# A change to a kernel

A Trainium2 kernel in raw Bass. Each change is traced through the code before it is run; then its result is given, and at the end why.

## The inputs

From the reference program:

~~~python
kernel_name = 'mk_seq_preln_d1_jaxref_r8_1cd66c'
~~~

The reference program's inputs, by name, type and shape:

~~~text
L0_attn_x: float32 [16, 256, 128]
L0_attn_Wq: float32 [8, 128, 128]
L0_attn_bq: float32 [8, 128]
L0_attn_Wk: float32 [8, 128, 128]
L0_attn_bk: float32 [8, 128]
L0_attn_Wv: float32 [8, 128, 128]
L0_attn_bv: float32 [8, 128]
L0_attn_Wo: float32 [8, 128, 128]
L0_attn_bo: float32 [8, 128]
L0_attn_g1: float32 [8, 128]
L0_attn_be1: float32 [8, 128]
L0_attn_g2: float32 [8, 128]
L0_attn_be2: float32 [8, 128]
L0_attn_W1: float32 [8, 128, 512]
L0_attn_c1: float32 [8, 512]
L0_attn_W2: float32 [8, 512, 128]
L0_attn_c2: float32 [8, 128]
L0_attn_gf: float32 [128]
L0_attn_bef: float32 [128]
L0_ffn_gamma: float32 [128]
L0_ffn_beta: float32 [128]
L0_ffn_router_w: float32 [8, 128]
L0_ffn_W1: float32 [8, 128, 512]
L0_ffn_W2: float32 [8, 512, 128]
~~~

## The kernel

This version passes the check below. Parts that the changes do not touch are left out, as marked.

~~~python
from contextlib import ExitStack
import numpy as np
import concourse.bass as bass
from concourse import mybir
F32 = mybir.dt.float32
F32R = mybir.dt.float32r
ALU = mybir.AluOpType
ACT = mybir.ActivationFunctionType
AX = mybir.AxisListType
P = 128
LAYERS = 8
EXPERTS = 8
HEADS, HEAD = 16, 8
FF = 4
HALVES = 8
T = 4
N = T * P
SLOTS = HALVES // 2
QKV = 3 * P
NORMS = 4 + 3 * HALVES
EPS = 1e-5
DEN_EPS = 1e-6
INV_TEMP = 1.0 / 1.5
KVW = P + HEADS
VW = P + 2
C_GIN, C_BIN = 0, 8
C_G1, C_B1 = 16, 24
C_BQ = 32
C_C1 = 40
C_GAMMA, C_BETA = 72, 73
C_END = 74
ROWS = 8
R_GIN, R_BIN, R_BO = 0, 1, 2
R_G1, R_B1, R_C2 = 3, 4, 5
R_BK = 6
def wait(eng, sem, count):
    if not isinstance(count, int) or count > 0:
        eng.wait_ge(sem, count)
def wait_apart(eng, sem, count, passed):
    wait(eng, sem, count)
    if not isinstance(count, int):
        eng.sem_inc(passed, 1)
def upto(l, s, h, per=1, base=0):
    return l * (HALVES * per) + per * (2 * s + h + 1 + base)
def build(nc, x, rows, cols, wqkv, wo, w1, w2, router, out):
    ctx = ExitStack()
    with ctx:
        def sb(name, shape, dt=F32):
            return ctx.enter_context(nc.sbuf_tensor(name, shape, dt))
        def sem(name):
            return ctx.enter_context(nc.semaphore(name))
        bank = [ctx.enter_context(nc.psum_tensor("ps01", [P, 2, 512], F32)),
                ctx.enter_context(nc.psum_tensor("ps23", [P, 2, 512], F32)),
                ctx.enter_context(nc.psum_tensor("ps45", [P, 2, 512], F32)),
                ctx.enter_context(nc.psum_tensor("ps67", [P, 2, 512], F32))]
        def ps(b):
            return bank[b // 2][:, b % 2, :]
# ... lines 58 to 158 left out
        def first_norm(u):
            return hid[u % 2][:, u // 2, :].rearrange("p (t n) -> p t n", t=T)
        LAST = LAYERS - 1
        w1_set = [next_w1, this_w1]
        w2_set = [other_w2, this_w2]
        def final_set(k, u):
            return 4 + k * HALVES + u
        def token_major(x):
            return x[:, :].rearrange("p (t n) -> p t n", t=T)
        def outer_rows(u):
            return (ek[0][:, :, :], ek[1][:, :, :], token_major(eq[0]), token_major(eq[1]))[u % 4]
        def expert_rows(u):
            return (att[0][:, :, :], att[1][:, :, :], token_major(qt[0]), token_major(qt[1]))[u % 4]
        START_BANK = (4, 5, 6, 7, 6, 7, 4, 5)
        block = ctx.enter_context(nc.Block())
        @block.sync
        def _(sp):
            def load_raw(l):
                if not isinstance(l, int) or l > 0:
                    wait_apart(sp, qkv_scaled, l * 8, sp_passed)
                    wait_apart(sp, w1_scaled, l * 8, sp_passed)
                    wait_apart(sp, bias_mm, l * 8, sp_passed)
                sp.dma_start(raw_qkv[:, :], wqkv[bass.ds(l, 1)].rearrange("l p n -> (l p) n")).then_inc(raw_in, 16)
                sp.dma_start(raw_w1[:, :], w1[bass.ds(l, 1)].rearrange("l p n -> (l p) n")).then_inc(raw_in, 16)
            def set_qkv(l):
                wait_apart(sp, qkv_split, l * 8 + 8, sp_passed)
                wait_apart(sp, kvp_mm, upto(l, -1, 1), sp_passed)
                sp.dma_start(this_qkv[:, :, :].bitcast(F32), next_qkv[:, :, :].bitcast(F32)).then_inc(qkv_in, 16)
            def set_wo(l):
                wait_apart(sp, wo_mm, upto(l, -1, 1), sp_passed)
                sp.dma_start(this_wo[:, :], wo[bass.ds(l, 1)].rearrange("l p n -> (l p) n")).then_inc(wo_in, 16)
            def set_w1(l):
                wait_apart(sp, w1_split, l * 8 + 8, sp_passed)
                wait_apart(sp, w1_mm, upto(l, -1, 1, per=FF), sp_passed)
                sp.dma_start(this_w1[:, :, :].bitcast(F32), next_w1[:, :, :].bitcast(F32)).then_inc(w1_in, 16)
            def set_w2(l):
                wait_apart(sp, w2_mm, upto(l, -1, 1), sp_passed)
                sp.dma_start(this_w2[:, :, :],
                             w2[bass.ds(l, 1)].rearrange("l (c p) n -> (l p) c n", p=P)).then_inc(w2_in, 16)
            def load_rows(l):
                wait_apart(sp, rows_summed, l * 8, sp_passed)
                sp.dma_start(row[:, bass.ds(l, 1)].rearrange("p l r n -> p (l r n)"),
                             rows[bass.ds(l, 1)].rearrange("l n -> (l n)").partition_broadcast(P)).then_inc(row_in, 16)
# ... lines 202 to 221 left out
            with sp.Fori(1, LAST) as l:
                layer(l)
            layer(LAST, last=True)
            for e in range(EXPERTS):
                if e == 0:
# ... lines 227 to 243 left out
        def _(pool):
# ... lines 245 to 283 left out
            def split_qkv(l):
                wait_apart(pool, qkv_scaled, l * 8 + 8, pool_passed)
                wait_apart(pool, qkv_in, l * 16, pool_passed)
                g.tensor_scalar(next_qkv[:, 0, :], scaled_qkv[:, :], 1.0, 0.0, ALU.mult, ALU.add).then_inc(qkv_split, 4)
                wait_apart(pool, qkv_split, l * 8 + 4, pool_passed)
                g.tensor_tensor(next_qkv[:, 1, :], scaled_qkv[:, :], next_qkv[:, 0, :].bitcast(F32),
                                ALU.subtract).then_inc(qkv_split, 4)
            def scale_w1(l):
                wait_apart(pool, raw_in, l * 32 + 32, pool_passed)
                wait_apart(pool, w1_split, l * 8, pool_passed)
                g.tensor_copy(gain1[:, :], col[:, bass.ds(l + C_G1, 1)]).then_inc(gain1_done, 8)
                wait_apart(pool, gain1_done, l * 8 + 8, pool_passed)
                g.tensor_scalar(scaled_w1[:, :], raw_w1[:, :], gain1[:, :], 0.0,
                                ALU.mult, ALU.add).then_inc(w1_scaled, 8)
            def hi_w1(l):
                wait_apart(pool, w1_scaled, l * 8 + 8, pool_passed)
                wait_apart(pool, w1_in, l * 16, pool_passed)
                g.tensor_scalar(next_w1[:, 0, :], scaled_w1[:, :], 1.0, 0.0, ALU.mult, ALU.add).then_inc(w1_split, 4)
            def lo_w1(l):
                wait_apart(pool, w1_split, l * 8 + 4, pool_passed)
                g.tensor_tensor(next_w1[:, 1, :], scaled_w1[:, :], next_w1[:, 0, :].bitcast(F32),
                                ALU.subtract).then_inc(w1_split, 4)
# ... lines 306 to 314 left out
            def inv_std1(l, s, h):
                inv_std(h, mv1_done, var1_done, pow1_done, rstd1_done, upto(l, s, h), x1_done, upto(l, s - 1, h))
            def inv_std2(l, s, h):
                inv_std(2 + h, mv2_done, var2_done, pow2_done, rstd2_done, upto(l, s, h, base=8),
                        x2_done, upto(l, s - 1, h, base=8))
            def rows_of(kind, l):
                return row[:, bass.ds(l, 1), kind, :].to_broadcast([P, T, P])
# ... lines 322 to 328 left out
            def resid_f(l, s, h, lw):
                wait_apart(pool, x1_done, upto(l, s, h), pool_passed)
                wait_apart(pool, s2_done, upto(l, s - 1, h), pool_passed)
                g.tensor_tensor(res_f[h][:, :, :], s1[h][:, :, :], rows_of(R_G1, lw), ALU.mult).then_inc(resf_mul, 1)
                wait_apart(pool, resf_mul, upto(l, s, h), pool_passed)
                g.tensor_tensor(res_f[h][:, :, :], res_f[h][:, :, :], rows_of(R_B1, lw), ALU.add).then_inc(resf_done, 1)
            def resid_a(l, s, h, lw):
                scale_resid(l, s, h, lw)
                offset_resid(l, s, h, lw)
            def scale_resid(l, s, h, lw):
                u = (2 * s + h) % HALVES
                wait_apart(pool, x2_done, upto(l, s, h, base=8), pool_passed)
                wait_apart(pool, s1_done, upto(l, s, h), pool_passed)
                g.tensor_tensor(res_a[:, u], s2[h][:, :, :], rows_of(R_GIN, lw), ALU.mult).then_inc(resa_mul, 1)
            def offset_resid(l, s, h, lw):
                u = (2 * s + h) % HALVES
                wait_apart(pool, resa_mul, upto(l, s, h), pool_passed)
                g.tensor_tensor(res_a[:, u], res_a[:, u], rows_of(R_BIN, lw), ALU.add).then_inc(resa_done, 1)
            def prep_router():
# ... lines 348 to 355 left out
                g.tensor_scalar(boff[:, :], ones[:, :], col[:, C_BETA:C_BETA + 1], 0.0, ALU.mult, ALU.add).then_inc(r_prep, 1)
            def prep_expert(e, until_scaled=None):
                dst = w1_set[e % 2]
                if until_scaled is not False:
                    wait(pool, raw_in, 32 * LAYERS + 16 * (e + 1))
                    wait(pool, w1_split, LAYERS * 8)
                    wait(pool, e_split, 2 * e)
                    g.tensor_scalar(scaled_w1[:, :], raw_w1[:, :], col[:, C_GAMMA:C_GAMMA + 1], 0.0,
                                    ALU.mult, ALU.add).then_inc(e_scaled, 1)
                if until_scaled:
                    return
                wait(pool, e_scaled, e + 1)
                if e == 0:
                    wait(pool, w1_in, LAYERS * 16)
                elif e == 1:
                    wait(pool, w1_mm, upto(LAST, SLOTS - 1, 1, per=FF))
                else:
                    wait(pool, up_mm[e % 2], FF * HALVES * (e // 2))
                g.tensor_scalar(dst[:, 0, :], scaled_w1[:, :], 1.0, 0.0, ALU.mult, ALU.add).then_inc(e_split, 1)
                wait(pool, e_split, 2 * e + 1)
                g.tensor_tensor(dst[:, 1, :], scaled_w1[:, :], dst[:, 0, :].bitcast(F32),
                                ALU.subtract).then_inc(e_split, 1)
            def start(u):
                inv_std(2 + u, mv2_done, var2_done, pow2_done, rstd2_done, u + 1)
            def start_resid(u):
                pool.wait_ge(x2_done, u + 1)
                g.tensor_tensor(res_a[:, u], first_norm(u), rows_of(R_BIN, 0), ALU.add).then_inc(resa_done, 1)
            start(0)
            start(1)
            pool.wait_ge(col_in, 16)
            scale_qkv(0)
            split_qkv(0)
            start(2)
            start(3)
            scale_w1(0)
            for u in range(4, HALVES):
                start(u)
            hi_w1(0)
            lo_w1(0)
            sum_rows(0)
            wait(pool, rows_summed, 8)
            for u in range(HALVES):
                start_resid(u)
            def final_inv(k, u):
                i = final_set(k, u)
                pool.wait_ge(f_mv[k], u + 1)
                if k > 0:
                    g.tensor_scalar(shift[i][:, :], mv[i][:, :, 0], -1.0, 0.0, ALU.mult, ALU.add)
                g.tensor_scalar(var[i][:, :], mv[i][:, :, 1], 1.0, EPS, ALU.mult, ALU.add).then_inc(f_var[k], 1)
                pool.wait_ge(f_var[k], u + 1)
                g.tensor_tensor(rstd[i][:, :], var[i][:, :], neg_half[:, :],
                                ALU.pow).then_inc(f_pow[k] if k > 0 else f_rstd[k], 1)
                if k > 0:
                    pool.wait_ge(f_pow[k], u + 1)
                    g.tensor_tensor(shift[i][:, :], shift[i][:, :], rstd[i][:, :], ALU.mult).then_inc(f_rstd[k], 1)
            def offset_input(u):
                g.tensor_tensor(x_all[:, u], x_all[:, u], row[:, LAYERS, R_B1:R_B1 + 1, :].to_broadcast([P, T, P]),
                                ALU.add).then_inc(f_offset, 1)
            def slot(l, s, first, last):
                p1, p2 = not first or s >= 1, not first or s >= 2
                lw1 = l if s >= 1 else l - 1
                lw2 = l if s >= 2 else l - 1
                if p1:
                    inv_std1(l, s - 1, 0)
                    inv_std1(l, s - 1, 1)
                    resid_f(l, s - 1, 0, lw1)
                    resid_f(l, s - 1, 1, lw1)
                if s == 1:
                    if not last:
                        scale_qkv(l + 1)
                    else:
                        prep_router()
                elif s == 2:
                    if not last:
                        scale_w1(l + 1)
                    else:
                        prep_expert(0, until_scaled=True)
                elif s == 3 and not last:
                    lo_w1(l + 1)
                if p2:
                    inv_std2(l, s - 2, 0)
                    scale_resid(l, s - 2, 0, lw2 + 1)
                    inv_std2(l, s - 2, 1)
                    offset_resid(l, s - 2, 0, lw2 + 1)
                    resid_a(l, s - 2, 1, lw2 + 1)
                if s == 0:
                    sum_rows(l + 1)
                elif s == 1:
                    wait_apart(pool, rows_summed, l * 8 + 16, pool_passed)
                    if not last:
                        split_qkv(l + 1)
                elif s == 2:
                    if not last:
                        hi_w1(l + 1)
                    else:
                        prep_expert(0, until_scaled=False)
                if last and s >= 1:
                    offset_input(s - 1)
                if last and s == 3:
                    final_inv(0, 0)
                    final_inv(0, 1)
                    prep_expert(1, until_scaled=True)
            for s in range(SLOTS):
                slot(0, s, True, False)
            with pool.Fori(1, LAST) as l:
                for s in range(SLOTS):
                    slot(l, s, False, False)
            for s in range(SLOTS):
                slot(LAST, s, False, True)
            def start_output(u):
                pool.wait_ge(f_norm[1], u + 1)
                g.tensor_tensor(res_a[:, u], x_all[:, u], outer_rows(u), ALU.add).then_inc(acc_done, 1)
            inv_std1(LAST, 3, 0)
            inv_std1(LAST, 3, 1)
            final_inv(1, 0)
            resid_f(LAST, 3, 0, LAST)
            inv_std2(LAST, 2, 0)
            final_inv(2, 0)
            final_inv(1, 1)
            scale_resid(LAST, 2, 0, LAYERS)
            resid_f(LAST, 3, 1, LAST)
            prep_expert(1, until_scaled=False)
            final_inv(2, 1)
            final_inv(0, 2)
            inv_std2(LAST, 2, 1)
            offset_resid(LAST, 2, 0, LAYERS)
            resid_a(LAST, 2, 1, LAYERS)
            final_inv(1, 2)
            start_output(0)
            start_output(1)
            inv_std2(LAST, 3, 0)
            inv_std2(LAST, 3, 1)
            final_inv(2, 2)
            offset_input(3)
            final_inv(0, 3)
            resid_a(LAST, 3, 0, LAYERS)
            resid_a(LAST, 3, 1, LAYERS)
            start_output(2)
            for u in range(HALVES):
                if 1 <= u and u + 3 < HALVES:
                    offset_input(u + 3)
                    final_inv(0, u + 3)
                if u + 3 < HALVES:
                    final_inv(1, u + 3)
                    final_inv(2, u + 3)
                    start_output(u + 3)
                if u == 3:
                    prep_expert(2, until_scaled=True)
            prep_expert(2, until_scaled=False)
            for e in range(3, EXPERTS):
                prep_expert(e)
        @block.scalar
        def _(act):
            a = nc.scalar
            def load_table(func, column, loaded, count):
                wait(act, loaded, count)
                a.activation(warm[:, column:column + 1], ones[:, 0:1], func).then_inc(loaded, 1)
            def phi_q(l, s, h):
                if s == 0 and h == 0:
                    wait(act, bias_done, l * 8 + 8)
                wait(act, q_mm, upto(l, s, h))
                wait_apart(act, qt_done, upto(l, s - 1, h), act_passed)
                a.activation(eq[h][:, :], ps(3 * h), ACT.Relu, bias=bq_neg[:, bass.ds(l, 1)], scale=-1.0).then_inc(q_rel, 1)
                wait(act, q_rel, upto(l, s, h))
                a.activation(eq[h][:, :], eq[h][:, :], ACT.Exp, scale=-1.0).then_inc(q_exp, 1)
            def phi_k(l, s, h):
                wait(act, kt_done, upto(l, s, h))
                wait(act, k_done, upto(l, s - 1, h))
                a.activation(ek[h][:, :, :], kt[h][:, :, :], ACT.Relu, scale=-1.0).then_inc(k_rel, 1)
                wait(act, k_rel, upto(l, s, h))
                a.activation(ek[h][:, :, :], ek[h][:, :, :], ACT.Exp, scale=-1.0).then_inc(k_exp, 1)
            def split_x1(l, s, h):
                wait(act, t1_mm, upto(l, s, h))
                wait(act, w1_mm, upto(l, s - 1, h, per=FF))
                a.activation(x1_hi[h][:, :], ps(7 if h == 0 else 0), ACT.Copy).then_inc(x1_hi_done, 1)
            def gelu(l, s, h, lw):
                if isinstance(l, int) and l == 0:
                    wait(act, resa_done, HALVES)
                for c in range(FF):
                    if c == 0:
                        wait(act, w2_mm, upto(l, s - 1, h))
                    wait_apart(act, w1_mm, upto(l, s, h, per=FF) - (FF - 1 - c), act_passed)
                    a.activation(hid[h][:, c, :], ps(3 + h + c), ACT.Gelu,
                                 bias=col[:, bass.ds(lw * FF + (C_C1 + c), 1)]).then_inc(hid_done, 1)
            def copy_att(l, s, h):
                wait(act, attt_mm, upto(l, s, h))
                wait(act, wo_mm, upto(l, s - 1, h))
                a.activation(att_t[h][:, :], ps(2 * h), ACT.Copy).then_inc(attt_sb, 1)
            def split_xt(l, s, h, b=None):
                u = (2 * s + h) % HALVES
                wait(act, t2_mm, upto(l, s, h, base=8))
                wait(act, kvp_mm, upto(l, s, h))
                a.activation(xt_hi[:, u], ps(4 + h if b is None else b), ACT.Copy).then_inc(xt_hi_done, 1)
            def scale_rows(i, src, dst, tile_sem):
                for t in range(T):
                    ins = a.activation(dst[:, t, :], src[:, t, :], ACT.Identity, bias=shift[i][:, t:t + 1],
                                       scale=rstd[i][:, t:t + 1])
                ins.then_inc(tile_sem, 1)
            def norm1(l, s, h):
                wait(act, rstd1_done, upto(l, s, h))
                scale_rows(h, s1[h], s1[h], x1_done)
            def norm2(l, s, h):
                wait(act, rstd2_done, upto(l, s, h, base=8))
                scale_rows(2 + h, s2[h], s2[h], x2_done)
            def start(u):
                act.wait_ge(rstd2_done, u + 1)
                scale_rows(2 + u, x_all[:, u], first_norm(u), x2_done)
            def start_split(u):
                split_xt(-1, u // 2, u % 2, b=START_BANK[u])
            start(0)
            start(1)
            start_split(0)
            start_split(1)
            start(2)
            start(3)
            def slot(l, s, first, last):
                p1, p2 = not first or s >= 1, not first or s >= 2
                lw = l if s >= 1 else l - 1
                phi_q(l, s, 0)
                phi_k(l, s, 0)
                if p1:
                    norm1(l, s - 1, 0)
                phi_q(l, s, 1)
                if p1:
                    split_x1(l, s - 1, 0)
                    norm1(l, s - 1, 1)
                phi_k(l, s, 1)
                if first and s == 0:
                    start_split(2)
                    start_split(3)
                    for u in range(4, HALVES):
                        start(u)
                    start_split(4)
                    start_split(5)
                if p1:
                    split_x1(l, s - 1, 1)
                    load_table(ACT.Gelu, 0, gelu_table, l * SLOTS + (s - 1))
                    gelu(l, s - 1, 0, lw)
                if p2:
                    norm2(l, s - 2, 0)
                if p1:
                    gelu(l, s - 1, 1, lw)
                copy_att(l, s, 0)
                copy_att(l, s, 1)
                if p2:
                    if not (last and s >= 2):
                        split_xt(l, s - 2, 0)
                    norm2(l, s - 2, 1)
                    if not (last and s >= 2):
                        split_xt(l, s - 2, 1)
                if first and s == 0:
                    start_split(6)
                    start_split(7)
                load_table(ACT.Exp, 1, exp_table, l * SLOTS + s)
            act.wait_ge(const_done, 1)
            for s in range(SLOTS):
                slot(0, s, True, False)
            with act.Fori(1, LAST) as l:
                for s in range(SLOTS):
                    slot(l, s, False, False)
            for s in range(SLOTS):
                slot(LAST, s, False, True)
            def sum_norm(u):
                act.wait_ge(f_rstd[1], u + 1)
                wait(act, acc_done, u - 3)
                wait(act, f_mv[2], u - 3)
                scale_rows(final_set(1, u), x_all[:, u], outer_rows(u), f_norm[1])
            def expert_norm(u):
                act.wait_ge(f_rstd[2], u + 1)
                act.wait_ge(f_norm[1], u + 1)
                wait(act, ft_mm, u - 3)
                scale_rows(final_set(2, u), outer_rows(u), expert_rows(u), f_norm[2])
            def split_rows(u):
                act.wait_ge(ft_mm, u + 1)
                a.activation(xt_hi[:, u], ps(7), ACT.Copy).then_inc(xn_hi, 1)
            def silu(r, k, u, buf):
                for c in range(FF):
                    wait_apart(act, up_mm[k], r * (FF * HALVES) + (FF * u + c + 1), act_passed)
                    a.activation(hid[buf][:, c, :], ps(c), ACT.Silu,
                                 bias=e_bias[:, bass.ds(r * 2 + k, 1), c]).then_inc(up_done[k], 1)
            norm1(LAST, 3, 0)
            norm1(LAST, 3, 1)
            split_x1(LAST, 3, 0)
            split_x1(LAST, 3, 1)
            sum_norm(0)
            gelu(LAST, 3, 0, LAST)
            norm2(LAST, 2, 0)
            gelu(LAST, 3, 1, LAST)
            expert_norm(0)
            sum_norm(1)
            split_rows(0)
            expert_norm(1)
            norm2(LAST, 2, 1)
            def exponentials(p):
                act.wait_ge(r_sub, p + 1)
                a.activation(ex[:, :, :], ex[:, :, :], ACT.Exp, scale=INV_TEMP).then_inc(r_ex, 1)
            act.wait_ge(eb_done, 1)
            wait(act, w2_mm, upto(LAST, 3, 1))
            silu(0, 0, 0, 0)
            split_rows(1)
            act.wait_ge(eb_done, 2)
            silu(0, 1, 0, 1)
            sum_norm(2)
            norm2(LAST, 3, 0)
            norm2(LAST, 3, 1)
            exponentials(0)
            expert_norm(2)
            act.wait_ge(down_mm[0], 1)
            silu(0, 0, 1, 0)
            split_rows(2)
            sum_norm(3)
            act.wait_ge(down_mm[1], 1)
            silu(0, 1, 1, 1)
            expert_norm(3)
            split_rows(3)
            sum_norm(4)
            for u in range(2, HALVES):
                if u % 2 == 0:
                    exponentials(u // 2)
                if u + 2 < HALVES:
                    expert_norm(u + 2)
                act.wait_ge(down_mm[0], u)
                silu(0, 0, u, 0)
                act.wait_ge(down_mm[1], u)
                silu(0, 1, u, 1)
                if u + 2 < HALVES:
                    split_rows(u + 2)
                if u + 3 < HALVES:
                    sum_norm(u + 3)
            def silu_sweep(r, k):
                wait(act, eb_done, r * 2 + (k + 1))
                before = (lambda n: r * HALVES + (n - HALVES)) if k == 0 else (lambda n: r * HALVES + n)
                for u in range(HALVES):
                    if u == 0 and k == 0:
                        wait(act, down_mm[0], r * HALVES)
                    if u < 2:
                        wait(act, down_mm[1 - k], before(HALVES - 1 + u))
                    else:
                        wait(act, down_mm[k], r * HALVES + (u - 1))
                    silu(r, k, u, u % 2)
            with act.Fori(1, EXPERTS // 2) as r:
                silu_sweep(r, 0)
                silu_sweep(r, 1)
        @block.vector
        def _(dve):
            d = nc.vector
            stats = [0]
            def moments(i, src, stats, mvs, count):
                for t in range(T):
                    ins = d.bn_stats(stat[i][:, t, :], src[:, t, :])
                ins.then_inc(stats, 1)
                wait_apart(dve, stats, count, dve_passed)
                for t in range(T):
                    ins = d.bn_aggr(mv[i][:, t, :], stat[i][:, t, :])
                ins.then_inc(mvs, 1)
            def keys_values(l, s, h):
                wait(dve, kvp_mm, upto(l, s, h))
                wait(dve, kvm_mm, upto(l, s - 1, h))
                for half in two:
                    b = (1, 4)[h] + half
                    src = ps(b).rearrange("p (t n) -> p t n", t=2)
                    bias = row[:, bass.ds(l, 1), R_BK:R_BK + 2, :]
                    ins = d.tensor_tensor(kt[h][:, 2 * half:2 * half + 2, :], src[:, :, 0:P],
                                          bias[:, 0, 0:1, :].to_broadcast([P, 2, P]), ALU.add)
                ins.then_inc(kt_done, 1)
                for half in two:
                    b = (1, 4)[h] + half
                    src = ps(b).rearrange("p (t n) -> p t n", t=2)
                    bias = row[:, bass.ds(l, 1), R_BK:R_BK + 2, :]
                    ins = d.tensor_tensor(v[h][:, 2 * half:2 * half + 2, 0:P], src[:, :, P:2 * P],
                                          bias[:, 0, 1:2, :].to_broadcast([P, 2, P]), ALU.add)
                ins.then_inc(v_done, 1)
            def queries(l, s, h):
                wait(dve, q_exp, upto(l, s, h))
                wait(dve, att_mm, upto(l, s - 1, h))
                d.scalar_tensor_tensor(out=qt[h][:, :], in0=ps(3 * h), scalar=bq_one[:, bass.ds(l, 1)],
                                       in1=eq[h][:, :], op0=ALU.add, op1=ALU.max).then_inc(qt_done, 1)
            def keys(l, s, h):
                wait(dve, k_exp, upto(l, s, h))
                d.scalar_tensor_tensor(out=kt[h][:, :, :], in0=kt[h][:, :, :], scalar=1.0,
                                       in1=ek[h][:, :, :], op0=ALU.add, op1=ALU.max).then_inc(k_done, 1)
            def mask_kv(l, s, h):
                wait(dve, kvm_mm, upto(l, s, h))
                wait(dve, att_mm, upto(l, s - 1, h))
                src = ps(1 + h).rearrange("p (q n) -> p q n", q=2)
                d.tensor_tensor(kv[h][:, :, 0:P], src[:, :, 0:P],
                                mask[:, 0:P].unsqueeze(1).to_broadcast([P, 2, P]), ALU.mult)
                for q in two:
                    ins = d.tensor_scalar(kv[h][:, q, P:KVW], mask[:, P:KVW], src[:, q, P:P + 1], None, ALU.mult)
                ins.then_inc(kv_done, 1)
            def attend(l, s, h):
                wait(dve, att_mm, upto(l, s, h))
                wait(dve, attt_mm, upto(l, s - 1, h))
                src = bank[h][:, :, 0:2 * KVW].rearrange("p b (t n) -> p b t n", t=2)
                d.tensor_scalar(den[h][:, :, :].rearrange("p (b t) c -> p b t c", b=2), src[:, :, :, P:KVW], DEN_EPS, None,
                                ALU.add).then_inc(den_done, 1)
                wait(dve, den_done, upto(l, s, h))
                d.reciprocal(rec[h][:, :, :], den[h][:, :, :]).then_inc(rec_done, 1)
                wait(dve, rec_done, upto(l, s, h))
                for b in two:
                    ins = d.tensor_tensor(
                        att[h][:, 2 * b:2 * b + 2, :].rearrange("p t (a c) -> p t a c", c=HEAD),
                        src[:, b, :, 0:P].rearrange("p t (a c) -> p t a c", c=HEAD),
                        rec[h][:, 2 * b:2 * b + 2, :].unsqueeze(3).to_broadcast([P, 2, HEADS, HEAD]), ALU.mult)
# ... lines 760 to 768 left out
            def moments1(l, s, h):
                wait(dve, s1_done, upto(l, s, h))
                wait(dve, rstd1_done, upto(l, s - 1, h))
                moments(h, s1[h], stat1_done, mv1_done, upto(l, s, h))
            def lo_x1(l, s, h):
                wait(dve, x1_hi_done, upto(l, s, h))
                wait(dve, w1_mm, upto(l, s - 1, h, per=FF))
                d.tensor_tensor(x1_lo[h][:, :], ps(7 if h == 0 else 0), x1_hi[h][:, :].bitcast(F32),
                                ALU.subtract).then_inc(x1_lo_done, 1)
            def add_res2(l, s, h, lastl=False):
                wait(dve, w2_mm, upto(l, s, h))
                wait(dve, resf_done, upto(l, s, h))
                if not (lastl and s >= 1):
                    wait(dve, t2_mm, upto(l, s - 1, h, base=8))
                wait(dve, resa_mul, upto(l, s - 1, h))
                d.tensor_tensor(s2[h][:, :, :], ps(3 if h == 0 else 6).rearrange("p (t n) -> p t n", t=T),
                                res_f[h][:, :, :], ALU.add).then_inc(s2_done, 1)
            def moments2(l, s, h):
                wait(dve, s2_done, upto(l, s, h))
                wait(dve, rstd2_done, upto(l, s - 1, h, base=8))
                moments(2 + h, s2[h], stat2_done, mv2_done, upto(l, s, h, base=8))
            def lo_xt(l, s, h, b=None):
                u = (2 * s + h) % HALVES
                wait(dve, xt_hi_done, upto(l, s, h, base=8))
                d.tensor_tensor(xt_lo[:, u], ps(4 + h if b is None else b), xt_hi[:, u].bitcast(F32), ALU.subtract).then_inc(xt_lo_done, 1)
# ... lines 794 to 806 left out
            def start(u):
                dve.wait_ge(x_in[u], 16)
                moments(2 + u, x_all[:, u], stat2_done, mv2_done, u + 1)
            def start_lo(u):
                lo_xt(-1, u // 2, u % 2, b=START_BANK[u])
# ... lines 812 to 818 left out
            def final_moments(k, u, src):
# ... lines 820 to 827 left out
                ins.then_inc(f_mv[k], 1)
            def stack_moments(u):
                wait(dve, resa_done, upto(LAST, 0, u, base=8))
                final_moments(0, u, res_a[:, u])
            def slot(l, s, first, last):
                p1, p2 = not first or s >= 1, not first or s >= 2
                if s == 0:
                    wait(dve, bias_done, l * 8 + 8)
                if p1:
                    moments1(l, s - 1, 0)
                keys_values(l, s, 0)
                if p1:
                    moments1(l, s - 1, 1)
                queries(l, s, 0)
                keys(l, s, 0)
                keys_values(l, s, 1)
                queries(l, s, 1)
                if p1:
                    lo_x1(l, s - 1, 0)
                if p2:
                    add_res2(l, s - 2, 1, last)
                mask_kv(l, s, 0)
                keys(l, s, 1)
                if p2:
                    moments2(l, s - 2, 0)
                if p1:
                    lo_x1(l, s - 1, 1)
                if first and s == 0:
                    start_lo(2)
                    start_lo(3)
                mask_kv(l, s, 1)
                attend(l, s, 0)
                attend(l, s, 1)
                if first and s == 0:
                    start_lo(4)
                    start_lo(5)
                if p2:
                    moments2(l, s - 2, 1)
                if last and s == 3:
                    stack_moments(0)
                    stack_moments(1)
                if p2 and not (last and s >= 2):
                    lo_xt(l, s - 2, 0)
                if p1:
                    add_res2(l, s - 1, 0, last)
                add_res1(l, s, 0)
                add_res1(l, s, 1)
                if first and s == 0:
                    start_lo(6)
                    start_lo(7)
                if p2 and not (last and s >= 2):
                    lo_xt(l, s - 2, 1)
                if s == 2 and not last:
                    biases(l + 1)
                if s == 2 and last:
                    dve.wait_ge(eb_mm, 1)
                    d.tensor_copy(r_bias[:, :], ps(1)[:, 0:EXPERTS]).then_inc(rb_done, 1)
                    d.tensor_copy(e_bias[:, 0, :], ps(1)[:, 260:260 + FF]).then_inc(eb_done, 1)
            for s in range(SLOTS):
                slot(0, s, True, False)
            with dve.Fori(1, LAST) as l:
                for s in range(SLOTS):
                    slot(l, s, False, False)
            for s in range(SLOTS):
                slot(LAST, s, False, True)
            def outer_residual(u):
                i = final_set(0, u)
                dve.wait_ge(f_rstd[0], u + 1)
                dve.wait_ge(f_offset, u + 1)
                y = kt[u % 2]
                for t in range(T):
                    ins = d.scalar_tensor_tensor(out=y[:, t, :], in0=res_a[:, u, t, :], scalar=mv[i][:, t, 0:1],
                                                 in1=row[:, LAYERS, R_G1, :], op0=ALU.subtract, op1=ALU.mult)
                ins.then_inc(f_gain, 1)
                dve.wait_ge(f_gain, u + 1)
                for t in range(T):
                    ins = d.scalar_tensor_tensor(out=x_all[:, u, t, :], in0=y[:, t, :], scalar=rstd[i][:, t:t + 1],
                                                 in1=x_all[:, u, t, :], op0=ALU.mult, op1=ALU.add)
                ins.then_inc(f_sum, 1)
                dve.wait_ge(f_sum, u + 1)
                final_moments(1, u, x_all[:, u])
            def expert_moments(u):
                dve.wait_ge(f_norm[1], u + 1)
                final_moments(2, u, outer_rows(u))
            def lo_rows(u):
                dve.wait_ge(xn_hi, u + 1)
                d.tensor_tensor(xt_lo[:, u], ps(7), xt_hi[:, u].bitcast(F32), ALU.subtract).then_inc(xn_lo, 1)
            steps = [0]
            def link(ins):
                steps[0] += 1
                ins.then_inc(r_step, 1)
                dve.wait_ge(r_step, steps[0])
            def logits(p):
                dve.wait_ge(r_mm, p + 1)
                link(d.tensor_tensor(ex[:, :, :], ps(6)[:, 0:2 * T * EXPERTS].rearrange("p (t e) -> p t e", t=2 * T),
                                     r_bias[:, :].unsqueeze(1).to_broadcast([P, 2 * T, EXPERTS]), ALU.add))
                link(d.tensor_reduce(mx[:, :], ex[:, :, :], AX.X, ALU.max))
                d.tensor_tensor(ex[:, :, :], ex[:, :, :], mx[:, :].unsqueeze(2).to_broadcast([P, 2 * T, EXPERTS]),
                                ALU.subtract).then_inc(r_sub, 1)
            def over_experts(x):
                return x[:, :].unsqueeze(2).to_broadcast([P, 2 * T, EXPERTS])
            def choose(src, k):
                link(d.tensor_reduce(mx[:, :], src[:, :, :], AX.X, ALU.max))
                link(d.tensor_tensor(key[:, :, :], src[:, :, :], over_experts(mx), ALU.is_equal))
                link(d.tensor_tensor(key[:, :, :], key[:, :, :],
                                     order[:, :].unsqueeze(1).to_broadcast([P, 2 * T, EXPERTS]), ALU.mult))
                link(d.tensor_reduce(mx[:, :], key[:, :, :], AX.X, ALU.max))
                link(d.tensor_tensor(best[k][:, :, :], key[:, :, :], over_experts(mx), ALU.is_equal))
            def routing(p):
                dve.wait_ge(r_ex, p + 1)
                choose(ex, 0)
                link(d.scalar_tensor_tensor(out=rest[:, :, :], in0=best[0][:, :, :], scalar=-2.0, in1=ex[:, :, :],
                                            op0=ALU.mult, op1=ALU.add))
                choose(rest, 1)
                d.tensor_reduce(total[:, :], ex[:, :, :], AX.X, ALU.add)
                link(d.tensor_tensor(best[0][:, :, :], best[0][:, :, :], best[1][:, :, :], ALU.add))
                link(d.reciprocal(total[:, :], total[:, :]))
                link(d.tensor_tensor(best[0][:, :, :], best[0][:, :, :], ex[:, :, :], ALU.mult))
                d.tensor_tensor(gate[:, :, 2 * T * p:2 * T * p + 2 * T].rearrange("p e t -> p t e"), best[0][:, :, :],
                                over_experts(total), ALU.mult).then_inc(gate_done, 1)
            def combine(r, k, u, b):
                wait(dve, down_mm[k], r * HALVES + (u + 1))
                for t in range(T):
                    ins = d.scalar_tensor_tensor(
                        out=res_a[:, u, t, :], in0=ps(b)[:, t * P:(t + 1) * P],
                        scalar=gate[:, bass.ds(r * 2 + k, 1), T * u + t], in1=res_a[:, u, t, :],
                        op0=ALU.mult, op1=ALU.add)
                ins.then_inc(comb[k], 1)
            moments1(LAST, 3, 0)
            moments1(LAST, 3, 1)
            add_res2(LAST, 2, 1, True)
            outer_residual(0)
            lo_x1(LAST, 3, 0)
            lo_x1(LAST, 3, 1)
            moments2(LAST, 2, 0)
            expert_moments(0)
            outer_residual(1)
            add_res2(LAST, 3, 0, True)
            stack_moments(2)
            expert_moments(1)
            moments2(LAST, 2, 1)
            lo_rows(0)
            outer_residual(2)
            dve.wait_ge(eb_mm, 2)
            d.tensor_copy(e_bias[:, 1, :], ps(5)[:, 0:FF]).then_inc(eb_done, 1)
            lo_rows(1)
            moments2(LAST, 3, 0)
            add_res2(LAST, 3, 1, True)
            moments2(LAST, 3, 1)
            expert_moments(2)
            stack_moments(3)
            def weigh(k, u):
                if k == 0:
                    dve.wait_ge(gate_done, u // 2 + 1)
                    dve.wait_ge(acc_done, u + 1)
                else:
                    dve.wait_ge(comb[0], u + 1)
                combine(0, k, u, 4 + k)
            logits(0)
            outer_residual(3)
            routing(0)
            weigh(0, 0)
            stack_moments(4)
            weigh(1, 0)
            lo_rows(2)
            expert_moments(3)
            outer_residual(4)
            stack_moments(5)
            expert_moments(4)
            lo_rows(3)
            weigh(0, 1)
            for u in range(2, HALVES):
                if u % 2 == 0:
                    logits(u // 2)
                if u + 4 < HALVES:
                    stack_moments(u + 4)
                if u % 2 == 0:
                    routing(u // 2)
                weigh(1, u - 1)
                if u + 3 < HALVES:
                    outer_residual(u + 3)
                if u + 2 < HALVES:
                    lo_rows(u + 2)
                if u + 3 < HALVES:
                    expert_moments(u + 3)
                if u == HALVES - 1:
                    dve.wait_ge(eb_mm, 3)
                    d.tensor_copy(e_bias[:, 2, :], ps(7)[:, 0:FF]).then_inc(eb_done, 1)
                weigh(0, u)
            dve.wait_ge(comb[0], HALVES)
            combine(0, 1, HALVES - 1, 5)
            def combine_sweep(r, k, last=False):
                for u in range(HALVES):
                    if u == 0:
                        wait(dve, comb[1 - k], r * HALVES + (HALVES if k == 1 else 0))
                    combine(r, k, u, 4 + u % 2)
                    if u == 3 and not last:
                        wait(dve, eb_mm, r * 2 + (k + 2))
                        d.tensor_copy(e_bias[:, bass.ds(r * 2 + (k + 1), 1), :],
                                      ps(7)[:, 0:FF].unsqueeze(1)).then_inc(eb_done, 1)
            with dve.Fori(1, EXPERTS // 2 - 1) as r:
                combine_sweep(r, 0)
                combine_sweep(r, 1)
            combine_sweep(EXPERTS // 2 - 1, 0)
            combine_sweep(EXPERTS // 2 - 1, 1, last=True)
        @block.tensor
        def _(pe):
            t_ = nc.tensor
            def three(out_, a_hi, a_lo, b_hi, b_lo):
                t_.matmul(out_, a_hi, b_hi, start=True, stop=False)
                t_.matmul(out_, a_hi, b_lo, start=False, stop=False)
                return t_.matmul(out_, a_lo, b_hi, start=False, stop=True)
            def project(l, s, h, first, last):
                u = (2 * s + h) % HALVES
                if s == 0 and h == 0:
                    wait(pe, qkv_in, l * 16 + 16)
                wait(pe, xt_lo_done, upto(l, s, h))
                if h == 1:
                    wait(pe, s2_done, upto(l, s - 2, 0))
                three(ps(3 * h), this_qkv[:, 0, 0:P], this_qkv[:, 1, 0:P], xt_hi[:, u], xt_lo[:, u]).then_inc(q_mm, 1)
                if h == 1 and not (last and s == 3):
                    wait(pe, xt_lo_done, (2 if s == 0 else HALVES) if first and s < 3 else upto(l, s - 3, 1, base=8))
                elif h == 0 and ((s == 3 and not last) or (first and s == 0)):
                    wait(pe, bias_done, l * 8 + (16 if s == 3 else 8))
                elif h == 0 and s == 3:
                    wait(pe, eb_done, 1)
                for t in range(T):
                    b = ps((1, 4)[h] + t // 2)[:, (t % 2) * 256:(t % 2) * 256 + 256]
                    tile = slice(t * P, (t + 1) * P)
                    ins = three(b, xt_hi[:, u, tile], xt_lo[:, u, tile], this_qkv[:, 0, P:QKV], this_qkv[:, 1, P:QKV])
                ins.then_inc(kvp_mm, 1)
            def key_value(l, s, h):
                wait(pe, k_done, upto(l, s, h))
                wait(pe, v_done, upto(l, s, h))
                for q in two:
                    for t in two:
                        ins = t_.matmul(ps(1 + h)[:, q * 256:q * 256 + P + 1], kt[h][:, 2 * q + t, :],
                                        v[h][:, 2 * q + t, 0:P + 1], start=t == 0, stop=t == 1)
                ins.then_inc(kvm_mm, 1)
            def attention(l, s, h, first):
                wait(pe, kv_done, upto(l, s, h))
                wait(pe, qt_done, upto(l, s, h))
                if h == 0:
                    wait(pe, x1_lo_done, upto(l, s - 1, 1))
                else:
                    wait(pe, hid_done, upto(l, s - 1, 0, per=FF) - 3)
                for t in range(T):
                    ins = t_.matmul(bank[h][:, t // 2, (t % 2) * KVW:(t % 2 + 1) * KVW], qt[h][:, t * P:(t + 1) * P],
                                    kv[h][:, t // 2, :], start=True, stop=True)
                ins.then_inc(att_mm, 1)
            def flip(b, src):
                for t in range(T):
                    ins = t_.transpose(ps(b)[:, t * P:(t + 1) * P], src[:, t, :], ident[:, :])
                return ins
            def flip_att(l, s, h):
                wait(pe, att_done, upto(l, s, h))
                flip(2 * h, att[h]).then_inc(attt_mm, 1)
            def out_proj(l, s, h):
                if s == 0 and h == 0:
                    wait(pe, wo_in, l * 16 + 16)
                wait(pe, attt_sb, upto(l, s, h))
                wait(pe, hid_done, upto(l, s - 1, 1, per=FF) - h)
                for t in range(T):
                    ins = t_.matmul(ps(7 - h)[:, t * P:(t + 1) * P], att_t[h][:, t * P:(t + 1) * P], this_wo[:, :],
                                    start=True, stop=True)
                ins.then_inc(wo_mm, 1)
            def flip_x1(l, s, h, tail=False):
                wait(pe, x1_done, upto(l, s, h))
                if h == 1 and not tail:
                    wait(pe, qt_done, upto(l, s + 1, 0))
                flip(7 if h == 0 else 0, s1[h]).then_inc(t1_mm, 1)
# ... lines 1099 to 1126 left out
            def flip_x2(l, s, h):
                wait(pe, x2_done, upto(l, s, h, base=8))
                wait(pe, hid_done, upto(l, s + 1, 1, per=FF) - 3 + h)
                flip(4 + h, s2[h]).then_inc(t2_mm, 1)
            def bias_products(l):
# ... lines 1132 to 1135 left out
                b = ps(1)
                t_.matmul(b[:, 0:2 * P], boff[:, :], raw_qkv[:, P:QKV], start=True, stop=True)
                t_.matmul(b[:, 256:257], raw_qkv[:, 0:P], col[:, bass.ds(l + C_BIN, 1)], start=True, stop=True)
                for c in range(FF):
                    ins = t_.matmul(b[:, 260 + c:261 + c], raw_w1[:, c * P:(c + 1) * P], col[:, bass.ds(l + C_B1, 1)],
                                    start=True, stop=True)
                ins.then_inc(bias_mm, 8)
            def router_bias():
                pe.wait_ge(r_prep, 4)
                t_.matmul(ps(1)[:, 0:EXPERTS], boff[:, :], r_raw[:, :], start=True, stop=True).then_inc(rb_mm, 1)
            def expert_bias(e, b, at):
                wait(pe, raw_in, 32 * LAYERS + (e * 16 + 16))
                for c in range(FF):
                    ins = t_.matmul(ps(b)[:, at + c:at + c + 1], raw_w1[:, c * P:(c + 1) * P],
                                    col[:, C_BETA:C_BETA + 1], start=True, stop=True)
                ins.then_inc(eb_mm, 1)
            pe.wait_ge(const_done, 1)
            def start(u):
                pe.wait_ge(x2_done, u + 1)
                if 4 <= u < 6:
                    pe.wait_ge(xt_lo_done, u - 1)
                elif u >= 6:
                    pe.wait_ge(v_done, 2)
                flip(START_BANK[u], first_norm(u)).then_inc(t2_mm, 1)
# ... lines 1160 to 1162 left out
            def slot(l, s, first, last):
                p1, p2 = not first or s >= 1, not first or s >= 2
                lw1 = l if s >= 1 else l - 1
                lw2 = l if s >= 2 else l - 1
                project(l, s, 0, first, last)
                project(l, s, 1, first, last)
                if first and s == 0:
                    start(2)
                    start(3)
                if p2:
                    ff_down(l, s - 2, 1, lw2, between=lambda: flip_x1(l, s - 1, 0))
                elif p1:
                    flip_x1(l, s - 1, 0)
                key_value(l, s, 0)
                if p1:
                    ff_up(l, s - 1, 0, lw1, between=lambda: flip_x1(l, s - 1, 1))
                key_value(l, s, 1)
                attention(l, s, 0, first)
                attention(l, s, 1, first)
                if p1:
                    ff_up(l, s - 1, 1, lw1)
                if first and s == 0:
                    start(4)
                    start(5)
                flip_att(l, s, 0)
                if p2 and not (last and s >= 2):
                    flip_x2(l, s - 2, 0)
                flip_att(l, s, 1)
                if p1:
                    ff_down(l, s - 1, 0, lw1)
                if first and s == 0:
                    pe.wait_ge(xt_lo_done, 6)
                out_proj(l, s, 0)
                out_proj(l, s, 1)
                if first and s == 0:
                    start(6)
                    start(7)
                if p2 and not (last and s >= 2):
                    flip_x2(l, s - 2, 1)
                if s == 2 and not last:
                    bias_products(l + 1)
                if s == 2 and last:
                    router_bias()
                    expert_bias(0, 1, 260)
            for s in range(SLOTS):
                slot(0, s, True, False)
            with pe.Fori(1, LAST) as l:
                for s in range(SLOTS):
                    slot(l, s, False, False)
            for s in range(SLOTS):
                slot(LAST, s, False, True)
            ff_down(LAST, 2, 1, LAST)
            flip_x1(LAST, 3, 0, tail=True)
            flip_x1(LAST, 3, 1, tail=True)
            ff_up(LAST, 3, 0, LAST)
            ff_up(LAST, 3, 1, LAST)
            ff_down(LAST, 3, 0, LAST)
            ff_down(LAST, 3, 1, LAST)
            def flip_rows(u):
                pe.wait_ge(f_norm[2], u + 1)
                wait(pe, xn_lo, u)
                flip(7, expert_rows(u)).then_inc(ft_mm, 1)
# ... lines 1225 to 1306 left out
            sweep(EXPERTS // 2 - 1, 0)
            sweep(EXPERTS // 2 - 1, 1, last=True)
            wait(pe, comb[1], (EXPERTS // 2 - 1) * HALVES + HALVES - 2)
            down(EXPERTS // 2 - 1, 1, HALVES - 1, 1, 5)
def kernel(**inputs):
# ... lines 1312 to 1315 left out
    A = "L0_attn_"
    def halves(y):
        return np.ascontiguousarray(y.reshape(HALVES, T, P, P).transpose(0, 2, 1, 3))
# ... lines 1319 to 1337 left out
    args = [nc.dram_tensor(k, v.shape, mybir.dt.from_np(v.dtype), kind="ExternalInput").ap() for k, v in arrays.items()]
    out = nc.dram_tensor("out", (HALVES, P, T, P), F32, kind="ExternalOutput").ap()
# ... lines 1340 to 1344 left out
~~~

## The check

Each version is built for the chip and then run in the instruction-level simulator with its race detector on. The run must end, and the outputs must be finite and agree with the reference within bounds. A version can fail by a data race, a semaphore race, a deadlock, NaN or inf, wrong values, a read of memory that it has not written, or a refusal by the build. The simulator fills memory that was never written with NaN and refuses most reads of bytes that still belong to an earlier tile.

## Change 1, to the kernel above

~~~diff
--- before.py
+++ after.py
@@ -454,7 +454,6 @@
                 if last and s == 3:
                     final_inv(0, 0)
                     final_inv(0, 1)
-                    prep_expert(1, until_scaled=True)
             for s in range(SLOTS):
                 slot(0, s, True, False)
             with pool.Fori(1, LAST) as l:
@@ -469,6 +468,7 @@
             inv_std1(LAST, 3, 1)
             final_inv(1, 0)
             resid_f(LAST, 3, 0, LAST)
+            prep_expert(1, until_scaled=True)
             inv_std2(LAST, 2, 0)
             final_inv(2, 0)
             final_inv(1, 1)
@@ -477,24 +477,34 @@
             prep_expert(1, until_scaled=False)
             final_inv(2, 1)
             final_inv(0, 2)
+            final_inv(0, 3)
             inv_std2(LAST, 2, 1)
+            offset_input(3)
             offset_resid(LAST, 2, 0, LAYERS)
+            final_inv(1, 2)
             resid_a(LAST, 2, 1, LAYERS)
-            final_inv(1, 2)
+            final_inv(1, 3)
+            final_inv(2, 2)
+            inv_std2(LAST, 3, 0)
+            inv_std2(LAST, 3, 1)
+            offset_input(4)
+            final_inv(0, 4)
+            final_inv(2, 3)
             start_output(0)
             start_output(1)
-            inv_std2(LAST, 3, 0)
-            inv_std2(LAST, 3, 1)
-            final_inv(2, 2)
-            offset_input(3)
-            final_inv(0, 3)
+            offset_input(5)
+            final_inv(0, 5)
             resid_a(LAST, 3, 0, LAYERS)
             resid_a(LAST, 3, 1, LAYERS)
             start_output(2)
-            for u in range(HALVES):
-                if 1 <= u and u + 3 < HALVES:
+            start_output(3)
+            for u in range(1, HALVES):
+                if u >= 3 and u + 3 < HALVES:
                     offset_input(u + 3)
                     final_inv(0, u + 3)
+                if u == 3:
+                    offset_input(7)
+                    final_inv(0, 7)
                 if u + 3 < HALVES:
                     final_inv(1, u + 3)
                     final_inv(2, u + 3)
@@ -645,28 +655,28 @@
             sum_norm(1)
             split_rows(0)
             expert_norm(1)
-            norm2(LAST, 2, 1)
             def exponentials(p):
                 act.wait_ge(r_sub, p + 1)
                 a.activation(ex[:, :, :], ex[:, :, :], ACT.Exp, scale=INV_TEMP).then_inc(r_ex, 1)
             act.wait_ge(eb_done, 1)
             wait(act, w2_mm, upto(LAST, 3, 1))
             silu(0, 0, 0, 0)
+            norm2(LAST, 2, 1)
             split_rows(1)
             act.wait_ge(eb_done, 2)
             silu(0, 1, 0, 1)
             sum_norm(2)
+            sum_norm(3)
+            expert_norm(2)
             norm2(LAST, 3, 0)
             norm2(LAST, 3, 1)
             exponentials(0)
-            expert_norm(2)
+            expert_norm(3)
             act.wait_ge(down_mm[0], 1)
             silu(0, 0, 1, 0)
             split_rows(2)
-            sum_norm(3)
             act.wait_ge(down_mm[1], 1)
             silu(0, 1, 1, 1)
-            expert_norm(3)
             split_rows(3)
             sum_norm(4)
             for u in range(2, HALVES):
@@ -965,17 +975,19 @@
             add_res2(LAST, 3, 0, True)
             stack_moments(2)
             expert_moments(1)
+            stack_moments(3)
             moments2(LAST, 2, 1)
             lo_rows(0)
             outer_residual(2)
             dve.wait_ge(eb_mm, 2)
             d.tensor_copy(e_bias[:, 1, :], ps(5)[:, 0:FF]).then_inc(eb_done, 1)
+            outer_residual(3)
             lo_rows(1)
+            add_res2(LAST, 3, 1, True)
             moments2(LAST, 3, 0)
-            add_res2(LAST, 3, 1, True)
+            expert_moments(2)
             moments2(LAST, 3, 1)
-            expert_moments(2)
-            stack_moments(3)
+            stack_moments(4)
             def weigh(k, u):
                 if k == 0:
                     dve.wait_ge(gate_done, u // 2 + 1)
@@ -984,17 +996,15 @@
                     dve.wait_ge(comb[0], u + 1)
                 combine(0, k, u, 4 + k)
             logits(0)
-            outer_residual(3)
+            expert_moments(3)
             routing(0)
             weigh(0, 0)
-            stack_moments(4)
+            stack_moments(5)
+            outer_residual(4)
             weigh(1, 0)
             lo_rows(2)
-            expert_moments(3)
-            outer_residual(4)
-            stack_moments(5)
+            lo_rows(3)
             expert_moments(4)
-            lo_rows(3)
             weigh(0, 1)
             for u in range(2, HALVES):
                 if u % 2 == 0:
~~~

### Trace

1. Hunks in order.
 - Pool `slot`: `prep_expert(1, until_scaled=True)` leaves slot(LAST, 3). It touches scaled_w1, raw_w1, e_scaled.
 - Pool tail: that call now follows `resid_f(LAST, 3, 0, LAST)`.
 - Pool tail: `final_inv(0,3..5)`, `final_inv(1,2..3)`, `final_inv(2,2..3)`, `offset_input(3..5)`, `inv_std2(LAST,3,*)` and `start_output(0..3)` are reordered. They touch x_all, var, rstd, shift, res_a, f_var, f_pow, f_rstd, f_offset, acc_done.
 - Pool loop: now `range(1, HALVES)`, with the guard `u >= 3` and an extra `if u == 3` block for index 7.
 - Act: `norm2(LAST,2,1)` moves after the first silu, and `sum_norm(3)`, `expert_norm(2)`, `expert_norm(3)` move earlier.
 - DVE: `stack_moments(3..5)`, `outer_residual(3)`, `outer_residual(4)`, `expert_moments(2..4)`, `add_res2(LAST,3,1)` and `lo_rows(3)` are reordered.

2. Moved `prep_expert(1, True)`. It waits raw_in >= 32*8+32, w1_split >= 64 and e_split >= 2. e_split reaches 2 in `prep_expert(0, until_scaled=False)` of slot(LAST, 2), and e_scaled reaches 2 before `prep_expert(1, until_scaled=False)`. The pair stays in order, with all its waits inside the function. Closed.

3. Can Pool block on `final_inv(0, 3)`, now before `inv_std2(LAST,2,1)`? It waits f_mv[0] >= 4, from `stack_moments(3)`. DVE runs that after `expert_moments(1)` and before `moments2(LAST,2,1)`. It waits resa_done >= 7*8+12 = 68, which is `resid_a(7,1,1)` in slot(LAST, 3). `expert_moments(1)` needs f_norm[1] >= 2, hence `final_inv(1,1)`, which is earlier on Pool. `add_res2(LAST,3,0)` needs resa_mul from `scale_resid(LAST,2,0)`, also earlier. No cycle.

4. `final_inv(1,2)` before `resid_a(LAST,2,1)` needs `outer_residual(2)`. That needs f_rstd[0] >= 3 and f_offset >= 3, both given, and it follows `lo_rows(0)`, which needs split_rows(0) and so expert_norm(0). None of these needs `resid_a(LAST,2,1)`. `final_inv(1,3)` needs `outer_residual(3)`: f_rstd[0] >= 4 and f_offset >= 4 are both issued earlier on Pool. The DVE copy between them waits eb_mm >= 2, whose issuing place on PE is left out, but the wait already stood there.

5. `final_inv(2,2)` needs `expert_moments(2)`, which DVE runs after `lo_rows(1)`, `add_res2(LAST,3,1)` and `moments2(LAST,3,0)`. `add_res2` waits resa_mul from `resid_a(LAST,2,1)`, earlier on Pool. `lo_rows(1)` waits on split_rows(1), which follows `norm2(LAST,2,1)` on Act, and `inv_std2(LAST,2,1)` is earlier on Pool. f_norm[1] >= 3 comes from sum_norm(2), which needs `final_inv(1,2)`. Closed.

6. `final_inv(2,3)` sits before `start_output(0)`. It needs `expert_moments(3)`, which DVE runs after logits(0) but before `weigh(0,0)`, the first waiter on acc_done. f_norm[1] >= 4 is sum_norm(3), directly after sum_norm(2). `final_inv(0,4)` needs `stack_moments(4)`: resa_done >= 69, from `offset_resid(LAST,2,0)`, earlier. `final_inv(0,5)` needs `stack_moments(5)`, after `weigh(0,0)`, whose acc_done >= 1 is `start_output(0)`, already issued. No cycle is seen.

7. Early Act writes. sum_norm(3) writes eq[1] through outer_rows(3) and `expert_norm(3)` writes qt[1]. Both have new addresses in the cycle of four and were unguarded by acc_done (u-3 = 0) before too. Their last layer users ended before w2_mm (LAST,3,1), waited on ahead of silu(0,0,0,0). sum_norm(4) overwrites ek[0] after acc_done >= 1 and f_mv[2] >= 1. These close.

8. Count `offset_input` and `final_inv(0, ·)` over the whole Pool stream. slot(LAST, s) for s = 1, 2, 3 offsets inputs 0, 1, 2; the tail offsets 3, 4, 5. The loop:
 - u = 1: the guard `u >= 3` is false; `final_inv(1,4)`, `final_inv(2,4)`, `start_output(4)`.
 - u = 2: false; index 5 for kinds 1 and 2, and output 5.
 - u = 3: `offset_input(6)`, `final_inv(0,6)`; then `if u == 3:` gives `offset_input(7)`, `final_inv(0,7)`. f_offset is now 8.
 - u = 4: `u >= 3 and u + 3 < HALVES` is 7 < 8, true: `offset_input(7)`, `final_inv(0,7)` again. f_offset is 9.
 - u = 5 to 7: u + 3 >= 8, nothing.
 Index 7 is therefore handled twice, where the former loop (u = 1 to 4) gave 4, 5, 6, 7 once.

9. Is the second pass ordered against DVE? `outer_residual(7)` runs in DVE's loop trip u = 4. It waits `f_rstd[0], u + 1` = 8 and `f_offset, u + 1` = 8, both met by Pool's u = 3 work. It then reads rstd[11] and x_all[:, 7] and writes x_all[:, 7]. Pool's second `offset_input(7)` has no wait of its own. The last wait ahead of it that could bind is in `start_output(6)` (f_norm[1] >= 7) or in `prep_expert(2, until_scaled=True)`; neither waits for `outer_residual(7)`, whose signals include f_gain, f_sum and f_mv[1] at 8. Pool's next such wait is `final_inv(1, 7)`, after the duplicate. Pool reads and writes x_all[:, 7] while DVE may do the same, and nothing orders the two.

10. Could it be harmless to order within Pool? The repeated `final_inv(0,7)` writes var[11], incrementing f_var[0] to 9, but then waits only f_var[0] >= 8, already true; the `pow` reads var[11] without a wait on the new write. It also rewrites rstd[11], which DVE's `scalar=rstd[i]` reads in `outer_residual(7)`. The Trainium skill's overview says engines run in parallel and synchronise only through semaphores, so issue order does not separate Pool and DVE here.

11. Values: even on a lucky schedule x_all[:, 7] receives the R_B1 row twice if the second add precedes the DVE sum. That is a second symptom, behind the unordered access. f_offset and f_rstd[0] are incremented by Pool alone, so no mixed-increment wait appears; the surplus produces no hang, since every wait is >=.

12. Weighing: the reordering before the loop closes as far as printed lines go; PE's `sweep`, `route` and the rest of its tail are left out. The duplicated index 7 appears on every schedule, with no ordering edge against DVE's in-place update of x_all[:, 7] and its read of rstd[11]. The forecast is a data race, ahead of the wrong values it may also bring.

Verdict before the run: it fails with a data race (chance of passing: 3 in 100).

### Result

The version failed with a data race.

~~~text
RaceCondition: Single-core race (core 0)
READ(var11) without proper synchronization with prior op WRITE(var11) which is Pool instruction #1032, but this READ is only synchronized with Pool instructions through #1027.
Prior Instruction I-1473 :  PL TensorScalarPtr wait:S[f_mv0]>=8 out=[dt.float32@var11_set:[[4, 128], [1, 4]]] in=[dt.float32@mv11_set+1:[[8, 128], [2, 4]], 1, 0.00001] op0=AluOpType.mult reverse0=False op1=AluOpType.add reverse1=False apply_transpose=False is_tensor_scalar_addr=False is_scalar_tensor_tensor=False is_tensor_tensor_scan=False negate_second_output=False  update:S[f_var0]++1
Current Instruction I-1475 :  PL TensorTensor wait:S[f_var0]>=8 out=[dt.float32@rstd11_set:[[4, 128], [1, 4]]] in=[dt.float32@var11_set:[[4, 128], [1, 4]], dt.float32@neg_half_set:[[4, 128], [1, 4]]] op=AluOpType.pow  update:S[f_rstd0]++1
~~~

## Trying a fix

Steps 8 and 10 found it: in `final_inv(0, 7)`, Pool instruction #1032 (I-1473) is the second write of var11, and I-1475's `wait:S[f_var0]>=8` was already met by the first. A repair must process index 7 once; narrowing the loop guard keeps the early call.

~~~diff
--- before.py
+++ after.py
@@ -500,5 +500,5 @@
             start_output(3)
             for u in range(1, HALVES):
-                if u >= 3 and u + 3 < HALVES:
+                if u == 3:
                     offset_input(u + 3)
                     final_inv(0, u + 3)
~~~

Indices 0 to 7 now each get one offset and one kind-0 inverse, so f_var[0] and f_offset end at 8 and the wait for 8 covers the only write of var11. The early `final_inv(0, 7)` needs `stack_moments(7)`, which DVE reaches after `weigh(0, 2)`; its acc_done >= 3 is already supplied. What remains is a fault hidden so far in the reordered tail, most likely against the left-out PE lines, though the printed waits close. Chance of passing: 84 in 100.

The patched version passed the check.

The pass confirms that handling index 7 once removes the reported race and that no other fault shows in the simulator; the patched version was not run on a chip. The patch cures the fault and adds no wait. It gives up none of the reordering, as index 7 stays early at u = 3. Deleting the `if u == 3:` block under the old guard would also give each index once, but later for index 7; that was not run.

## Why change 1 failed

The rule comes from the message: a Pool read needs a wait or an explicit drain that covers Pool's latest write. A `>= u + 1` count covers it only while each index is written once. The kernel before the change kept to that: its loop gave 4, 5, 6 and 7 once each, at u = 1 to 4.

Both operands of the reported pair span all 128 partitions, so each core reads what it wrote. The Trainium skill's GPSIMD page warns about partitions written by a different core, so it does not show harm for that pair. The same duplicate also adds row `R_B1` to `x_all[:, 7]` again, unordered with the DVE update in `outer_residual(7)`. Separate engines are ordered only by semaphores, so a chip is exposed there. The contents of that row are not printed, and the effect was not run.

The trace in hindsight. The forecast was right. Step 8 decided it by the count of index 7, and step 10 described the pair that the message reported.

Steps 9 and 12 put the Pool against DVE conflict on `x_all[:, 7]` first, while the message stopped at the Pool pair. That conflict follows from the code but was not reported. The patched version lacks it and the double addition of step 11, since index 7 runs once.

The pass also settles the deadlock doubts of steps 3 to 6 and the buffer reuse of step 7 for the simulator, as the patched version keeps those reorderings. Steps 5 and 6 rested in part on left-out PE lines, and step 4 named one such place, for `eb_mm`.

To carry over. When a software-pipelined loop is shifted and a special case is added beside a guard, list every index each helper receives over the prologue and all trips. A repeated index makes its `>= u + 1` wait already true, so it no longer orders the new write.
